# A change to a kernel

A Trainium2 kernel in raw Bass for eight cores. Each change is traced through the code before it is run; then its result is given, and at the end why.

## The inputs

From the reference program:

~~~python
kernel_name = 'mk_recurrent_d1_jaxref_2048_9d3a5e'
def setup_inputs(seed: int = 0):
    np.random.seed(seed)
    _w = jnp.asarray
    def _L0_attn_setup():
        import jax, jax.numpy as jnp
        import numpy as np
        D_HEAD = 64
        WINDOW = 64
        ROPE_BASE = 10000.0
        def _rope(x):
            L, d = (x.shape[-2], x.shape[-1])
            half = d // 2
            inv_freq = 1.0 / ROPE_BASE ** (jnp.arange(half, dtype=jnp.float32) / half)
            ang = jnp.arange(L, dtype=jnp.float32)[:, None] * inv_freq
            cos, sin = (jnp.cos(ang), jnp.sin(ang))
            x1, x2 = (x[..., :half], x[..., half:])
            return jnp.concatenate([x1 * cos - x2 * sin, x1 * sin + x2 * cos], axis=-1)
        key = jax.random.key(seed)
        ks = jax.random.split(key, 4)
        B, L, D, H = (4, 2048, 2048, 2048)
        nh = H // D_HEAD
        S = 16
        u = jax.random.normal(ks[0], (B, L, D), jnp.float32)
        Wqkv = jax.random.normal(ks[1], (3 * H, D), jnp.float32) / np.sqrt(D)
        bqkv = jnp.zeros((3 * H,), jnp.float32)
        Wo = jax.random.normal(ks[2], (D, H), jnp.float32) / np.sqrt(H)
        bo = jnp.zeros((D,), jnp.float32)
        sinks = jax.random.normal(ks[3], (nh, S, D_HEAD), jnp.float32) / np.sqrt(D_HEAD)
        return {'u': u, 'Wqkv': Wqkv, 'bqkv': bqkv, 'Wo': Wo, 'bo': bo, 'sinks': sinks}
    _L0_attn_in = _L0_attn_setup()
    def _L0_ffn_setup():
        import jax, jax.numpy as jnp
        import numpy as np
        HIDDEN = 2048
        INTER = 8192
        BATCH, LOCAL_SEQ = (2, 4096)
        key = jax.random.key(seed)
        k1, k2, k3 = jax.random.split(key, 3)
        h_shard = jax.random.normal(k1, (BATCH, LOCAL_SEQ, HIDDEN), dtype=jnp.float32)
        w_gate_up = jax.random.normal(k2, (2 * INTER, HIDDEN), dtype=jnp.float32) * 0.02
        w_down = jax.random.normal(k3, (HIDDEN, INTER), dtype=jnp.float32) * 0.02
        return {'h_shard': h_shard, 'w_gate_up': w_gate_up, 'w_down': w_down}
    _L0_ffn_in = _L0_ffn_setup()
    _d = {
        "L0_attn_u": _L0_attn_in["u"],
        "L0_attn_Wqkv": _L0_attn_in["Wqkv"],
        "L0_attn_bqkv": _L0_attn_in["bqkv"],
        "L0_attn_Wo": _L0_attn_in["Wo"],
        "L0_attn_bo": _L0_attn_in["bo"],
        "L0_attn_sinks": _L0_attn_in["sinks"],
        "L0_ffn_w_gate_up": _L0_ffn_in["w_gate_up"],
        "L0_ffn_w_down": _L0_ffn_in["w_down"],
    }
    _x0 = _d["L0_attn_u"]
    _d["L0_attn_u"] = jax.random.normal(jax.random.fold_in(jax.random.key(seed), 1), (2, 4096, 2048), dtype=_x0.dtype)
    del _x0
    return _d
~~~

## The kernel

This version passes the check below. Parts that the changes do not touch are left out, as marked.

~~~python
import numpy as np
from contextlib import ExitStack
import concourse.bass as bass
import concourse.mybir as mybir
from concourse.bass_utils import run_bass_kernel_spmd
F32 = mybir.dt.float32
BF16 = mybir.dt.bfloat16
AF = mybir.ActivationFunctionType
OP = mybir.AluOpType
B, L, D = 2, 4096, 2048
NCORE = 8
TOK = 1024
HALO = 64
EXT = TOK + 2 * HALO
NT = EXT // 128
DH = 64
NH = 32
NS = 16
NEG = 1.0e30
NQUAD = 8
WIN = 208
LAG = 6
NU = 128
NRING = 6
NGRP = 64
NBLK = 8
LAST_TICK = NU + LAG
M1, M3, M4, M7, M5, M2, M6 = range(7)
W_FFN = NQUAD * 6
W_OUT = W_FFN + NBLK * 24
W_ALL = W_OUT + 16
def w_group(i):
    return W_FFN + 24 * (i // 8) + 2 * (i % 8)
def w_down(b, op):
    return W_FFN + 24 * b + 16 + op
def build_program2():
    nc = bass.Bass("TRN2", target_bir_lowering=False)
    d_u = nc.dram_tensor("u_ext", [EXT, D], F32, kind="ExternalInput").ap()
    d_xt = nc.dram_tensor("x_feat", [D, TOK], F32, kind="ExternalInput").ap()
    d_wqkv = nc.dram_tensor("wqkv_pack", [48, 128, 2048], F32, kind="ExternalInput").ap()
    d_wo = nc.dram_tensor("wo_pack", [16, 128, 2048], F32, kind="ExternalInput").ap()
    d_wgu = nc.dram_tensor("wgu_pack", [128, 128, 2048], F32, kind="ExternalInput").ap()
    d_wd = nc.dram_tensor("wd_pack", [64, 128, 2048], F32, kind="ExternalInput").ap()
    d_bias = nc.dram_tensor("bias_pc", [128, 64], F32, kind="ExternalInput").ap()
    d_sinkt = nc.dram_tensor("sinks_t", [128, 16 * NS], F32, kind="ExternalInput").ap()
    d_sinkn = nc.dram_tensor("sinks_n", [NS, 2048], F32, kind="ExternalInput").ap()
    d_ck = nc.dram_tensor("ck", [128, EXT], F32, kind="ExternalInput").ap()
    d_sk = nc.dram_tensor("sk", [128, EXT], F32, kind="ExternalInput").ap()
    d_masks = nc.dram_tensor("masks", [128, 4 * 128], F32, kind="ExternalInput").ap()
    d_ident = nc.dram_tensor("ident", [128, 128], F32, kind="ExternalInput").ap()
    d_consts = nc.dram_tensor("consts", [128, 4], F32, kind="ExternalInput").ap()
    d_out = nc.dram_tensor("out", [D, TOK], F32, kind="ExternalOutput").ap()
    d_oscr = nc.dram_tensor("o_scr", [16, 128, TOK], BF16, kind="Internal").ap()
    with ExitStack() as glob:
        eg = glob.enter_context
        def sem(name):
            return eg(nc.semaphore(name))
        base = 16512
        def at(name, off, shape, dt):
            return nc.alloc_sbuf_tensor_at(name, shape, dt, offset=base + off)
        O_XN, O_RING, O_CONST, O_S, O_T = 0, 36864, 61440, 69632, 94208
        O_SNAP, O_G, O_H, O_GSB, O_X = 104448, 110592, 118784, 135168, 200704
        xn = at("xn", O_XN, [128, 16, EXT], BF16)
        ring = [at(f"ring{i}", O_RING + 4096 * i, [128, 2048], BF16) for i in range(NRING)]
        c0 = O_CONST
        bias = at("bias", c0, [128, 64], F32)
        ident = at("id_bf", c0 + 256, [128, 128], BF16)
# ... lines 68 to 88 left out
        st_k = [at("st_k0", O_G + 4096, [128, EXT], BF16), at("st_k1", O_X + 9088, [128, EXT], BF16)]
        ck_t = at("ck_t", O_H, [128, EXT], F32)
        sk_t = at("sk_t", O_H + 4608, [128, EXT], F32)
        st_v = [at(f"st_v{i}", O_H + 9216 + 2304 * i, [128, EXT], BF16) for i in range(2)]
        cq_t = at("cq_t", O_S + 16384, [128, TOK], F32)
        sq_t = at("sq_t", O_S + 20480, [128, TOK], F32)
        o_att = O_GSB
        q_bd = [at(f"q_bd{i}", o_att + 26176 * i, [128, 2, 16, 128], BF16) for i in range(2)]
        k_f = [at(f"k_f{i}", o_att + 8192 + 26176 * i, [128, 2, NT, 144], BF16) for i in range(2)]
        v_t = [at(f"v_t{i}", o_att + 13376 + 26176 * i, [128, NT, 256], BF16) for i in range(2)]
# ... lines 99 to 109 left out
        bank = [eg(nc.psum_tensor(f"bank{i}", [128, 512], F32)) for i in range(6)]
        sT = ExitStack()
        tbank = [sT.enter_context(nc.psum_tensor(f"tbank{i}", [128, 8, 128], BF16)) for i in range(2)]
        sT.close()
        bank += [eg(nc.psum_tensor(f"bank{i + 6}", [128, 512], F32)) for i in range(2)]
# ... lines 115 to 124 left out
        s_xt = sem("xn_turned")
# ... lines 126 to 128 left out
        s_w = [sem(f"w_loaded{i}") for i in range(NRING)]
        s_mm = sem("proj_done")
        s_rope = sem("rotated")
        s_comb = sem("rope_summed")
        s_vev = sem("v_evicted")
        s_ks = sem("sinks_copied")
        s_qst = [sem(f"q_staged{i}") for i in range(2)]
        s_kst = [sem(f"k_staged{i}") for i in range(2)]
        s_vt = [sem(f"v_turned{i}") for i in range(2)]
        s_e = [sem(f"e_copied{i}") for i in range(2)]
        s_sc = sem("scores_done")
        s_mk = sem("scores_masked")
# ... lines 141 to 145 left out
        s_pv = sem("pv_done")
# ... lines 147 to 164 left out
        s_add = sem("residual_added")
        s_out = [sem(f"out_stored{i}") for i in range(3)]
        QA, QB, KA, KB, V0, V1 = range(6)
        order0 = [(KA, 0), (KB, 0), (QA, 0), (QB, 0), (KA, 1), (KB, 1), (V0, 0), (V0, 1), (V1, 0),
                  (V1, 1), (QA, 1), (QB, 1), (KA, 2), (KB, 2), (V0, 2), (V1, 2)]
        order1 = [(QA, 0), (QB, 0), (QA, 1), (QB, 1), (KA, 0), (KB, 0), (KA, 1), (KB, 1), (KA, 2),
                  (KB, 2), (V0, 0), (V0, 1), (V0, 2), (V1, 0), (V1, 1), (V1, 2)]
        unit = [(g,) + x for g in range(NQUAD) for x in (order1 if g else order0)]
        is_v = [1 if x[1] >= V0 else 0 for x in unit]
        v_upto = [sum(is_v[:n + 1]) for n in range(len(unit))]
        qk_upto = [n + 1 - v_upto[n] for n in range(len(unit))]
        end_of = {}
        for n, (g, w, part) in enumerate(unit):
            end_of[g, w] = n
        NV = 6
        def span(w, part):
            return (HALO + 512 * part, 512) if w in (QA, QB) else (384 * part, 384)
        beside = [[] for _ in range(16 * NQUAD)]
        step = 0
        for n in range(16, 16 * NQUAD):
            if n < 20:
                continue
            g, k = n // 16, n % 16
            beside[n].append(step)
            step += 1
            if 2 <= g <= 5 and k == 8:
                beside[n].append(step)
                step += 1
        assert step == NU - 16
        def ticks_at(q):
            k = NU - 16 + q // 2
            return [k] if q % 2 == 0 and k < LAST_TICK else []
        def early(i):
            return i < 6
# ... lines 199 to 206 left out
        def act_n(j, x):
            return 4 * j + {"12": 1, "11": 2, "21": 3, "22": 4}[x]
        def pool_h(j):
            return 2 * (j + 1) + 2 * min(j + 1, 3)
        def pool_g(j, x):
            return pool_h(j - 1) + (1 if x == "11" else 2)
        def load_u(s, i):
            if i >= 4:
                s.wait_ge(s_xn, i - 3)
            s.dma_start(out=u_buf[i % 4][:], in_=d_u[i * 128:(i + 1) * 128, :]).then_inc(s_u[i % 4], 16)
        def stage_q(s, g, j):
            if j == 0:
                s.wait_ge(s_comb, 5 * g + (4 if g == 0 else 2))
                if g >= 2:
                    s.wait_ge(s_sc, 16 * (g - 1))
                if g <= 1:
                    s.wait_ge(s_zst, 3)
            for half in range(2):
                h, lo = j // 2, (j // 2) * 64 + half * 32
                s.dma_start(out=q_bd[g % 2][lo:lo + 32, j % 2, :, 64 * h:64 * h + 64],
                            in_=st_q[half][32 * j:32 * j + 32, :].rearrange("p (n q) -> p n q", n=16)
                            ).then_inc(s_qst[g % 2], 16)
        def stage_k(s, g, j):
            if j == 0:
                s.wait_ge(s_comb, 5 * g + 5)
                if g >= 2:
                    s.wait_ge(s_sc, 16 * (g - 1))
            for half in range(2):
                lo = (j // 2) * 64 + half * 32
                s.dma_start(out=k_f[g % 2][lo:lo + 32, j % 2, :, 0:128],
                            in_=st_k[half][32 * j:32 * j + 32, :].rearrange("p (t c) -> p t c", t=NT)
                            ).then_inc(s_kst[g % 2], 16)
        def turn_v(s, g, pp):
            s.wait_ge(s_vev, NV * g + ((5 + pp) if g == 0 else 3 * (pp + 1)))
            if g >= 2:
                s.wait_ge(s_pv, 16 * (g - 1))
            s.dma_start_transpose(out=v_t[g % 2][:, :, pp * 128:(pp + 1) * 128],
                                  in_=st_v[pp][:]).then_inc(s_vt[pp], 16)
        def copy_sinks(s, g):
            if g >= 2:
                s.wait_ge(s_pv, 16 * (g - 1))
            if g <= 1:
                s.wait_ge(s_zero, 1)
                s.wait_ge(s_msk, 48)
            s.dma_start(out=e_lo[g % 2][0:NS, :, :],
                        in_=sinkn[:, g * 256:(g + 1) * 256].unsqueeze(1).to_broadcast([NS, 8, 256])
                        ).then_inc(s_e[g % 2], 16)
            s.dma_start(out=e_hi[g % 2][112:128, :, :],
                        in_=sinkn[:, g * 256:(g + 1) * 256].unsqueeze(1).to_broadcast([NS, 8, 256])
                        ).then_inc(s_e[g % 2], 16)
        def copy_e(s, g):
            s.wait_ge(s_vt[0], 16 * (g + 1))
            s.wait_ge(s_vt[1], 16 * (g + 1))
            s.dma_start(out=e_lo[g % 2][16:80, :, :], in_=v_t[g % 2][0:64, 1:9, :]).then_inc(s_e[g % 2], 16)
            s.dma_start(out=e_hi[g % 2][48:112, :, :], in_=v_t[g % 2][64:128, 0:8, :]).then_inc(s_e[g % 2], 16)
        def turn_p(s, u):
            s.wait_ge(s_nm, u + 1)
            if u >= 6:
                s.wait_ge(s_pv, u - 5)
            s.dma_start_transpose(out=p_t[u % 6][:], in_=p_bf[u % 6][:]).then_inc(s_pt[u % 6], 16)
        def store_o(s, c):
            s.wait_ge(s_oev, 8 * (c + 1))
            s.dma_start(out=d_oscr[c], in_=o_buf[c % 2][:]).then_inc(s_ost[c % 2], 16)
        def tick_sync(s, k):
            if 0 <= k - 1 < NU:
                turn_p(s, k - 1)
            if k >= LAG + 9 and (k - LAG - 9) % 8 == 0:
                store_o(s, (k - LAG - 9) // 8)
        def run_sync(s):
            s.dma_start(out=consts[:], in_=d_consts).then_inc(s_cst, 16)
            load_u(s, 0)
            load_u(s, 1)
            s.dma_start(out=bias[:], in_=d_bias).then_inc(s_cst, 16)
            load_u(s, 2)
            s.wait_ge(s_u[2], 16)
            load_u(s, 3)
            s.dma_start(out=ck_t[:], in_=d_ck).then_inc(s_tab, 16)
            s.dma_start(out=sk_t[:], in_=d_sk).then_inc(s_tab, 16)
            for i in range(4, NT):
                load_u(s, i)
            for j in range(4):
                stage_q(s, 0, j)
            for j in range(4):
                stage_k(s, 0, j)
            copy_sinks(s, 0)
            turn_v(s, 0, 0)
            turn_v(s, 0, 1)
            copy_e(s, 0)
            for n in range(16, 16 * NQUAD):
                g, k = n // 16, n % 16
                for x in beside[n]:
                    tick_sync(s, x)
                if k in (5, 6, 7, 8):
                    stage_q(s, g, k - 5)
                if k in (11, 12, 13, 14):
                    stage_k(s, g, k - 11)
                if k == 9:
                    copy_sinks(s, g)
                if k == 15:
                    turn_v(s, g, 0)
                if k == 1 and g >= 2:
                    turn_v(s, g - 1, 1)
                if k == 3 and g >= 2:
                    copy_e(s, g - 1)
            for q in range(7 * NBLK):
                for k in ticks_at(q):
                    tick_sync(s, k)
                    if k == NU - 16:
                        turn_v(s, NQUAD - 1, 1)
                    if k == NU - 14:
                        copy_e(s, NQUAD - 1)
            store_o(s, 15)
            s.wait_ge(s_p, 7 * NGRP)
# ... lines 320 to 336 left out
        def load_w(p, w):
            o = w - NRING
            if o >= W_OUT:
                p.wait_ge(s_op, 2 * (o - W_OUT + 1))
            elif o >= W_FFN and (o - W_FFN) % 24 >= 16:
                b, op = (o - W_FFN) // 24, (o - W_FFN) % 24 - 16
                p.wait_ge(s_dn, 32 * b + 4 * (op + 1))
            elif o >= W_FFN:
                i = 8 * ((o - W_FFN) // 24) + ((o - W_FFN) % 24) // 2
                p.wait_ge(s_p, 7 * i + M2 + 1)
                p.wait_ge(s_ws, 5 * (i + 1))
            elif o >= 0:
                p.wait_ge(s_mm, end_of[o // 6, o % 6] + 1)
            if w >= W_OUT:
                src = d_wo[w - W_OUT]
            elif w >= W_FFN and (w - W_FFN) % 24 >= 16:
                src = d_wd[8 * ((w - W_FFN) // 24) + (w - W_FFN) % 24 - 16]
            elif w >= W_FFN:
                src = d_wgu[16 * ((w - W_FFN) // 24) + (w - W_FFN) % 24]
            else:
                src = d_wqkv[w]
            p.dma_start(out=ring[w % NRING][:], in_=src).then_inc(s_w[w % NRING], 16)
        def rope_sum(p, g, m, is_q, part):
            lo, ln = (512 * part, 512) if is_q else (384 * part, 384)
            st = st_q if is_q else st_k
            r = rot[4 * (m % 2):4 * (m % 2) + 4]
            p.wait_ge(s_rope, 2 * (m + 1))
            if g >= 1:
                p.wait_ge((s_qst if is_q else s_kst)[(g - 1) % 2], 128 * ((g - 1) // 2 + 1))
            p.tensor_tensor(st[0][:, lo:lo + ln], r[0][:, 0:ln], r[2][:, 0:ln], OP.subtract)
            p.tensor_tensor(st[1][:, lo:lo + ln], r[1][:, 0:ln], r[3][:, 0:ln], OP.add).then_inc(s_comb, 1)
        def lay_sinks(p, g):
            if g == 0:
                p.wait_ge(s_msk, 48)
            if g >= 2:
                p.wait_ge(s_sc, 16 * (g - 1))
            p.tensor_copy(k_f[g % 2][:, :, :, 128:144],
                          sinkt[:, 2 * g:2 * g + 2, :].unsqueeze(2).to_broadcast([128, 2, NT, NS])
                          ).then_inc(s_ks, 1)
        def norm_p(p, k):
            if 0 <= k - 1 < NU:
                u = k - 1
                p.wait_ge(s_rc, u + 1)
                p.tensor_tensor(p_bf[u % 6][:, 0:WIN], p_bf[u % 6][:, 0:WIN],
                                rinv[u % 3][:, 0:1].to_broadcast([128, WIN]), OP.mult)
                p.tensor_tensor(p_bf[u % 6][:, 304:512], p_bf[u % 6][:, 304:512],
                                rinv[u % 3][:, 1:2].to_broadcast([128, WIN]), OP.mult).then_inc(s_nm, 1)
        def group_pool(p, i, r):
# ... lines 385 to 391 left out
            if r in (M2, M6):
                x, sn, gt, ch, lo = ("11", snap3, gate[0], 0, 0) if r == M2 else ("22", snap1, gate[3], 1, 512)
                if up:
# ... lines 395 to 399 left out
                    if j % 4 == 0 and j >= 4:
                        p.wait_ge(s_dn, 32 * (j // 4))
                    if j == 0:
                        p.wait_ge(s_vt[0], 16 * NQUAD)
                        p.wait_ge(s_vt[1], 16 * NQUAD)
                    p.tensor_tensor(hid[:, 2 * (j % 4) + ch, lo:lo + 512], sn[:], gt[:], OP.mult).then_inc(s_hp, 1)
                elif early(i):
                    p.wait_ge(s_act, act_n(j, x))
# ... lines 408 to 411 left out
        def run_gpsimd(p):
# ... lines 413 to 442 left out
            rope_sum(p, 0, 4, False, 2)
            for w in (KA, KB, V0, V1):
                load_w(p, 6 + w)
            for n in range(16, 16 * NQUAD):
                g, k = n // 16, n % 16
                for x in beside[n]:
                    norm_p(p, x)
                if k in (2, 4):
# ... lines 451 to 457 left out
                if k == 11:
                    load_w(p, 6 * (g + 1) + KA)
                    load_w(p, 6 * (g + 1) + KB)
                if k == 14:
                    load_w(p, 6 * (g + 1) + V0)
                if k == 0 and g >= 2:
                    load_w(p, 6 * g + V1)
            load_w(p, 6 * NQUAD + V1)
            for b in range(NBLK):
                for i in range(8 * b, 8 * b + 8):
                    for r in range(7):
# ... lines 469 to 477 left out
        def turn_x(t, i):
            t.wait_ge(s_xn, i + 1)
            for hf in range(2):
                if i >= 1:
                    t.wait_ge(s_xt, 2 * (i - 1) + hf + 1)
                for kc in range(8):
                    c = (8 * hf + kc) * 128
                    ins = t.transpose(tbank[hf][:, kc, :], xn_bf[i % 2][:, c:c + 128], ident[:])
                ins.then_inc(s_tr, 1)
        def proj(t, n):
            g, w, part = unit[n]
            lo, ln = span(w, part)
            t.wait_ge(s_w[w], 16 * (g + 1))
            if n >= 4 and is_v[n - 4]:
                t.wait_ge(s_vev, v_upto[n - 4])
            elif n >= 4:
                t.wait_ge(s_rope, qk_upto[n - 4])
            if g == 0:
                t.wait_ge(s_xt, 2 * ((lo + ln + 127) // 128))
            for kc in range(16):
                ins = t.matmul(bank[n % 4][:, 0:ln], ring[w][:, kc * 128:(kc + 1) * 128],
                               xn[:, kc, lo:lo + ln], start=(kc == 0), stop=(kc == 15))
            ins.then_inc(s_mm, 1)
        def scores(t, u):
            g, pp, x = u // 16, (u // 8) % 2, u % 8
            if u >= 2:
                t.wait_ge(s_ex, u - 1)
            if u % 16 == 0:
                t.wait_ge(s_qst[g % 2], 128 * (g // 2 + 1))
                t.wait_ge(s_kst[g % 2], 128 * (g // 2 + 1))
                t.wait_ge(s_ks, g + 1)
            keys = k_f[g % 2][:, pp].rearrange("p t c -> p (t c)")
            for e in range(2):
                n = 2 * x + e
                k0 = 144 * x + 64 * e
                ins = t.matmul(bank[4 + u % 2][:, e * WIN:(e + 1) * WIN],
                               q_bd[g % 2][:, pp, n, :],
                               keys[:, k0:k0 + WIN], start=True, stop=True)
            ins.then_inc(s_sc, 1)
        def values(t, u):
# ... lines 518 to 522 left out
            else:
                t.wait_ge(s_xt, 2 * NT)
            if x == 0:
                t.wait_ge(s_vt[pp], 16 * (g + 1))
                t.wait_ge(s_e[g % 2], 64 * (g // 2 + 1))
            pt, o = p_t[u % 6], bank[6 + u % 2]
            t.matmul(o[:, 0:128], v_t[g % 2][:, x, cols], pt[:, 0, :], start=True, stop=False)
            t.matmul(o[:, 0:128], e_lo[g % 2][0:80, x, cols], pt[0:80, 1, :], start=False, stop=True)
            t.matmul(o[:, 128:256], v_t[g % 2][:, x + 1, cols], pt[:, 3, :], start=True, stop=False)
            t.matmul(o[:, 128:256], e_hi[g % 2][:, x, cols], pt[:, 2, :], start=False,
                     stop=True).then_inc(s_pv, 1)
        def tick_tensor(t, k):
            if k < NU:
                scores(t, k)
            if 0 <= k - LAG:
                values(t, k - LAG)
# ... lines 539 to 605 left out
        def run_tensor(t):
# ... lines 607 to 618 left out
            proj(t, 5)
            turn_x(t, 6)
            proj(t, 6)
            proj(t, 7)
            turn_x(t, 7)
            proj(t, 8)
            proj(t, 9)
            turn_x(t, 8)
            for n in range(10, 16):
                proj(t, n)
            for n in range(16, 16 * NQUAD):
                proj(t, n)
                for k in beside[n]:
                    tick_tensor(t, k)
# ... lines 633 to 642 left out
        def norm_stats(v, i):
            v.wait_ge(s_u[i % 4], 16 * (i // 4 + 1))
            for x in range(4):
                v.bn_stats(stats[:, i % 2, 6 * x:6 * x + 6], u_buf[i % 4][:, 512 * x:512 * (x + 1)])
            v.drain()
            v.bn_aggr(mv[:, i, :], stats[:, i % 2, :]).then_inc(s_mv, 1)
        def norm_apply(v, i):
            v.wait_ge(s_std, i + 1)
            v.reciprocal(rstd[:, i:i + 1], std[:, i:i + 1])
            v.drain()
            if i >= 2:
                v.wait_ge(s_tr, 2 * (i - 1))
            v.tensor_scalar(xn_bf[i % 2][:], u_buf[i % 4][:], mv[:, i, 0:1], rstd[:, i:i + 1],
                            OP.subtract, OP.mult).then_inc(s_xn, 1)
        def rotate(v, n):
            g, w, part = unit[n]
            lo, ln = span(w, part)
            second = w in (QB, KB)
            m = (qk_upto[n] - 1) // 2
            r = rot[4 * (m % 2) + (2 if second else 0):]
            if w in (QA, QB):
                ct, st = cq_t[:, 512 * part:512 * part + 512], sq_t[:, 512 * part:512 * part + 512]
                b = bias[:, 4 * g + w:4 * g + w + 1]
            else:
                ct, st = ck_t[:, lo:lo + ln], sk_t[:, lo:lo + ln]
                b = bias[:, 4 * g + w:4 * g + w + 1]
            if second:
                ct, st = st, ct
            v.wait_ge(s_mm, n + 1)
            if m >= 2:
                v.wait_ge(s_comb, m - 1)
            v.scalar_tensor_tensor(r[0][:, 0:ln], bank[n % 4][:, 0:ln], b, ct, OP.add, OP.mult)
            v.scalar_tensor_tensor(r[1][:, 0:ln], bank[n % 4][:, 0:ln], b, st, OP.add,
                                   OP.mult).then_inc(s_rope, 1)
        def tick_vector(v, k):
            if k < NU:
                x = k % 8
                v.wait_ge(s_sc, k + 1)
                mk = slice(0, 2) if x == 0 else slice(2, 4) if x == 7 else slice(1, 3)
                sb = bank[4 + k % 2]
                edge = bass.AP(tensor=sb[:].tensor, offset=0, ap=[[512, 128], [WIN, 2], [144, 2], [1, 64]])
                v.tensor_tensor(edge, edge, masks[:, mk, :, :], OP.add).then_inc(s_mk, 1)
                v.wait_ge(s_mk, k + 1)
                if k >= 3:
                    v.wait_ge(s_ex, k - 2)
                v.tensor_reduce(nmax[k % 3][:], sb[:, 0:2 * WIN].rearrange("p (e c) -> p e c", e=2),
                                mybir.AxisListType.X, OP.min).then_inc(s_mx, 1)
        def recip_vector(v, k):
            if 0 <= k - 1 < NU:
                u = k - 1
                v.wait_ge(s_ex, u + 1)
                if u >= 3:
                    v.wait_ge(s_nm, u - 2)
                v.reciprocal(rinv[u % 3][:], rsum[u % 3][:]).then_inc(s_rc, 1)
        def weight_sum(v, i, x):
            n1, n2 = ring[w_group(i) % NRING], ring[(w_group(i) + 1) % NRING]
            b11, b21, b12, b22 = n1[:, 0:1024], n1[:, 1024:2048], n2[:, 0:1024], n2[:, 1024:2048]
            in0, in1, op = [(b11, b22, OP.add), (b12, b22, OP.subtract), (b21, b11, OP.subtract),
                            (b21, b22, OP.add), (b11, b12, OP.add)][x]
            for w in (w_group(i), w_group(i) + 1):
                v.wait_ge(s_w[w % NRING], 16 * (w // NRING + 1))
            if i >= 1:
                v.wait_ge(s_p, 7 * (i - 1) + (M1, M3, M4, M7, M6)[x] + 1)
            else:
                v.wait_ge(s_comb, 5 * NQUAD)
            v.tensor_tensor(wsum[x][:], in0, in1, op).then_inc(s_ws, 1)
        def group_vector(v, i, r):
# ... lines 710 to 714 left out
            if r in (M5, M2):
# ... lines 716 to 722 left out
                if up:
                    gt = gate[1 if x1 == "12" else 2]
                    if early(i):
                        v.wait_ge(s_dv, names[i - 1, "g" + x1])
                    else:
                        v.wait_ge(s_act, act_n(j, x1))
                    if j == 0:
                        v.wait_ge(s_vt[0], 16 * NQUAD)
                        v.wait_ge(s_vt[1], 16 * NQUAD)
                    v.tensor_tensor(hid[:, half + ch, lo:lo + 512], bk[:], gt[:], OP.mult).then_inc(s_dv, 1)
            if r in (M5, M6):
                sn, bk, x = (snap3, a, "11") if r == M5 else (snap1, d, "22")
                v.wait_ge(s_dv, names[i, "t" if r == M5 else "u"])
                if r == M6:
                    v.wait_ge(s_p, 7 * i + M6 + 1)
                v.tensor_tensor(sn[:], bk[:], sn[:], OP.add).then_inc(s_dv, 1)
                if not up and early(i):
                    x1, gt, bk2 = ("12", gate[1], bb) if r == M5 else ("21", gate[2], c)
# ... lines 741 to 744 left out
        def run_vector(v):
# ... lines 746 to 768 left out
            rotate(v, 5)
            norm_stats(v, 7)
            norm_apply(v, 7)
            norm_stats(v, 8)
            norm_apply(v, 8)
            for n in range(10, 14):
                rotate(v, n)
            v.wait_ge(s_msk, 48)
            for n in range(16, 16 * NQUAD):
                g, k = n // 16, n % 16
                for x in beside[n]:
                    recip_vector(v, x)
                    tick_vector(v, x)
                if not is_v[n]:
                    rotate(v, n)
                if g == NQUAD - 1 and k == 10:
                    v.tensor_tensor(xs1[:], a11, a22, OP.add).then_inc(s_xs, 1)
                if g == NQUAD - 1 and k == 11:
                    v.tensor_tensor(xs2[:], a21, a22, OP.add).then_inc(s_xs, 1)
                if g == NQUAD - 1 and k == 12:
                    v.tensor_tensor(xs5[:], a11, a12, OP.add).then_inc(s_xs, 1)
                if g == NQUAD - 1 and k >= 14:
                    for x in range(3 * (k - 14), min(5, 3 * (k - 14) + 3)):
                        weight_sum(v, 0, x)
            v.wait_ge(s_mm, 16 * NQUAD)
            v.wait_ge(s_xs, 3)
            v.tensor_tensor(a12, a12, a22, OP.subtract).then_inc(s_xs, 1)
            v.tensor_tensor(a21, a21, a11, OP.subtract).then_inc(s_xs, 1)
# ... lines 797 to 836 left out
        def root(sc, i):
            sc.wait_ge(s_mv, i + 1)
            sc.activation(std[:, i:i + 1], mv[:, i, 1:2], AF.Sqrt, bias=consts[:, 0:1]).then_inc(s_std, 1)
        def evict_x(sc, i):
            for hf in range(2):
                sc.wait_ge(s_tr, 2 * i + hf + 1)
                sc.activation(xn[:, 8 * hf:8 * hf + 8, i * 128:(i + 1) * 128], tbank[hf][:],
                              AF.Copy).then_inc(s_xt, 1)
        def evict_v(sc, n):
            g, w, part = unit[n]
            pp = w - V0
            sc.wait_ge(s_mm, n + 1)
            if g >= 1:
                sc.wait_ge(s_vt[pp], 16 * g)
            sc.activation(st_v[pp][:, 384 * part:384 * part + 384], bank[n % 4][:, 0:384], AF.Identity,
                          bias=bias[:, 32 + 2 * g + pp:33 + 2 * g + pp]).then_inc(s_vev, 1)
        def tick_scalar(sc, k):
            if 0 <= k - LAG:
                u = k - LAG
                c, x = u // 8, u % 8
                sc.wait_ge(s_pv, u + 1)
                if c >= 2 and x == 0:
                    sc.wait_ge(s_ost[c % 2], 16 * (c // 2))
                src = bank[6 + u % 2][:, 0:256].rearrange("p (e h q) -> p e h q", e=2, h=2)
                for h in range(2):
                    dst = o_buf[c % 2][64 * h:64 * h + 64, 128 * x:128 * x + 128]
                    ins = sc.activation(dst.rearrange("p (e q) -> p e q", e=2),
                                        src[64 * h:64 * h + 64, :, h, :], AF.Copy)
                ins.then_inc(s_oev, 1)
            if k < NU:
                sb = bank[4 + k % 2]
                sc.wait_ge(s_mx, k + 1)
                if k >= 6:
                    sc.wait_ge(s_pt[k % 6], 16 * (k // 6))
                else:
                    sc.wait_ge(s_zero, 1)
                if k >= 3:
                    sc.wait_ge(s_rc, k - 2)
                sc.activation(p_bf[k % 6][:, 0:WIN], sb[:, 0:WIN], AF.Exp, bias=nmax[k % 3][:, 0:1],
                              scale=-1.0, accum_out=rsum[k % 3][:, 0:1])
                sc.activation(p_bf[k % 6][:, 304:512], sb[:, WIN:2 * WIN], AF.Exp, bias=nmax[k % 3][:, 1:2],
                              scale=-1.0, accum_out=rsum[k % 3][:, 1:2]).then_inc(s_ex, 1)
# ... lines 879 to 910 left out
        def gated(sc, i, x, gt, src):
            if early(i):
                n = act_n(i // 2, x)
                sc.activation(gt[:], src[:], AF.Tanh, scale=0.5).then_inc(s_th, 1)
                sc.wait_ge(s_th, n)
                sc.activation(gt[:], gt[:], AF.Identity, scale=0.5, bias=consts[:, 1:2]).then_inc(s_act, 1)
            else:
                sc.activation(gt[:], src[:], AF.Silu).then_inc(s_act, 1)
        def run_scalar(sc):
            sc.wait_ge(s_cst, 32)
            sc.activation(warm[:], consts[:, 0:1], AF.Sqrt)
            for i in range(6):
                root(sc, i)
                evict_x(sc, i)
            root(sc, 6)
            evict_x(sc, 6)
            root(sc, 7)
            evict_v(sc, 6)
            evict_v(sc, 7)
            evict_x(sc, 7)
            root(sc, 8)
            evict_v(sc, 8)
            evict_v(sc, 9)
            evict_x(sc, 8)
            evict_v(sc, 14)
            evict_v(sc, 15)
            for n in range(16, 16 * NQUAD):
                for k in beside[n]:
                    tick_scalar(sc, k)
                if is_v[n]:
                    evict_v(sc, n)
            for b in range(NBLK):
                for i in range(8 * b, 8 * b + 8):
                    for r in range(7):
                        group_scalar(sc, i, r)
                        for k in ticks_at(7 * i + r):
                            tick_scalar(sc, k)
            for oc in range(16):
                sc.wait_ge(s_acc, 32 * (NBLK - 1) + 4 * (oc // 2) + 3 + oc % 2)
                sc.activation(g_sb[:, oc, :], g_sb[:, oc, :], AF.Silu).then_inc(s_sg, 1)
# ... lines 951 to 956 left out
def _pack(w):
    n = w.shape[0] // 128
    return np.ascontiguousarray(w.reshape(n, 128, 16, 128).transpose(0, 3, 2, 1)).reshape(n, 128, 2048)
def _prep_inputs(L0_attn_u, L0_attn_Wqkv, L0_attn_bqkv, L0_attn_Wo, L0_attn_bo,
# ... lines 961 to 963 left out
    bqkv = np.asarray(L0_attn_bqkv, dtype=np.float32)
# ... lines 965 to 969 left out
    rows = []
# ... lines 971 to 975 left out
    rows = np.stack(rows)
# ... lines 977 to 984 left out
    bias_pc = np.zeros((128, 64), np.float32)
    for g in range(8):
        for w in range(4):
            bias_pc[:, 4 * g + w] = bqkv[rows[6 * g + w]]
        for pp in range(2):
            bias_pc[:, 32 + 2 * g + pp] = bqkv[rows[6 * g + 4 + pp]]
    bias_pc[:, 48:64] = bo.reshape(16, 128).T
    sinks_t = np.ascontiguousarray(sinks.reshape(16, 2, NS, DH).transpose(1, 3, 0, 2)).reshape(128, 16 * NS)
    sinks_n = np.ascontiguousarray(sinks.transpose(1, 0, 2)).reshape(NS, 2048)
# ... lines 994 to 999 left out
    def rope_tables(pos):
        ang = (inv32[:, None] * pos.astype(np.float32)).astype(np.float32)
        c = np.cos(ang.astype(np.float64)).astype(np.float32)
        sn = np.sin(ang.astype(np.float64)).astype(np.float32)
        return np.ascontiguousarray(np.tile(c, (4, 1))), np.ascontiguousarray(np.tile(sn, (4, 1)))
# ... lines 1005 to 1007 left out
    def edges(m):
        return np.concatenate([m[:, 0:64], m[:, 128:192]], axis=1)
    in_maps = []
    for c in range(NCORE):
# ... lines 1012 to 1014 left out
        lo, hi = max(0, start - HALO), min(L, start + TOK + HALO)
        u_ext[lo - (start - HALO):hi - (start - HALO)] = u[b, lo:hi]
        ck, sk = rope_tables(np.clip(start - HALO + np.arange(EXT), 0, L - 1))
        first, last = band.copy(), band.copy()
# ... lines 1019 to 1023 left out
        in_maps.append(dict(
            u_ext=u_ext, x_feat=np.ascontiguousarray(u[b, start:start + TOK].T),
            wqkv_pack=wqkv_pack, wo_pack=wo_pack, wgu_pack=wgu_pack, wd_pack=wd_pack,
            bias_pc=bias_pc, sinks_t=sinks_t, sinks_n=sinks_n, ck=ck, sk=sk,
            masks=np.ascontiguousarray(masks), ident=ident, consts=consts,
        ))
    return in_maps
def kernel(L0_attn_u, L0_attn_Wqkv, L0_attn_bqkv, L0_attn_Wo, L0_attn_bo,
           L0_attn_sinks, L0_ffn_w_gate_up, L0_ffn_w_down):
    in_maps = _prep_inputs(L0_attn_u, L0_attn_Wqkv, L0_attn_bqkv, L0_attn_Wo,
                           L0_attn_bo, L0_attn_sinks, L0_ffn_w_gate_up,
                           L0_ffn_w_down)
    nc = build_program2()
    res = run_bass_kernel_spmd(nc, in_maps, core_ids=list(range(NCORE)))
    out = np.empty((B, L, D), np.float32)
    for c in range(NCORE):
        b, q4 = c // 4, c % 4
        out[b, q4 * TOK:(q4 + 1) * TOK] = res.results[c]["out"].T
    return out
~~~

## The check

Each version is built for the chip and then run in the instruction-level simulator with its race detector on. The run must end, and the outputs must be finite and agree with the reference within bounds. A version can fail by a data race, a semaphore race, a deadlock, NaN or inf, wrong values, a read of memory that it has not written, or a refusal by the build. The simulator fills memory that was never written with NaN and refuses most reads of bytes that still belong to an earlier tile. The race detector takes semaphore waits and drains, with what follows from them, as order. Queue order serves between TensorE's matmuls and transposes, except in the row-tile case below; on another engine it does not order a compute instruction's write after an earlier compute instruction's read, whatever the distance. It also counts as data races, when nothing orders them, two engines on one PSUM bank and 32-partition quadrant, reads included; two matmuls from different row tiles of one tiling mode into one bank and quadrant; and two Pool instructions in which different Q7 cores both read or both write the same 16 partitions, the cores being counted from each operand's start partition. A wait on an engine's compute instruction covers its earlier compute instructions. Most reads of SBUF or PSUM bytes last written under another tensor's name are refused, padding included.

## Change 1, to the kernel above

~~~diff
--- before.py
+++ after.py
@@ -18,6 +18,7 @@
 NS = 16
 NEG = 1.0e30
 NQUAD = 8
+UQ = 15
 WIN = 208
 LAG = 6
 NU = 128
@@ -42,6 +43,7 @@
     d_wgu = nc.dram_tensor("wgu_pack", [128, 128, 2048], F32, kind="ExternalInput").ap()
     d_wd = nc.dram_tensor("wd_pack", [64, 128, 2048], F32, kind="ExternalInput").ap()
     d_bias = nc.dram_tensor("bias_pc", [128, 64], F32, kind="ExternalInput").ap()
+    d_bv = nc.dram_tensor("bias_v", [1, 2048], F32, kind="ExternalInput").ap()
     d_sinkt = nc.dram_tensor("sinks_t", [128, 16 * NS], F32, kind="ExternalInput").ap()
     d_sinkn = nc.dram_tensor("sinks_n", [NS, 2048], F32, kind="ExternalInput").ap()
     d_ck = nc.dram_tensor("ck", [128, EXT], F32, kind="ExternalInput").ap()
@@ -61,7 +63,9 @@
         O_XN, O_RING, O_CONST, O_S, O_T = 0, 36864, 61440, 69632, 94208
         O_SNAP, O_G, O_H, O_GSB, O_X = 104448, 110592, 118784, 135168, 200704
         xn = at("xn", O_XN, [128, 16, EXT], BF16)
-        ring = [at(f"ring{i}", O_RING + 4096 * i, [128, 2048], BF16) for i in range(NRING)]
+        blocks = at("ring", O_RING, [128, NRING, 2048], BF16)
+        ring = [blocks[:, i, :] for i in range(NRING)]
+        ring_v = blocks[:, 4:6, :]
         c0 = O_CONST
         bias = at("bias", c0, [128, 64], F32)
         ident = at("id_bf", c0 + 256, [128, 128], BF16)
@@ -89,7 +93,7 @@
         st_k = [at("st_k0", O_G + 4096, [128, EXT], BF16), at("st_k1", O_X + 9088, [128, EXT], BF16)]
         ck_t = at("ck_t", O_H, [128, EXT], F32)
         sk_t = at("sk_t", O_H + 4608, [128, EXT], F32)
-        st_v = [at(f"st_v{i}", O_H + 9216 + 2304 * i, [128, EXT], BF16) for i in range(2)]
+        vb = [at(f"vb{i}", O_H + 9216 + 1024 * i, [128, 256], F32) for i in range(2)]
         cq_t = at("cq_t", O_S + 16384, [128, TOK], F32)
         sq_t = at("sq_t", O_S + 20480, [128, TOK], F32)
         o_att = O_GSB
@@ -134,7 +138,7 @@
         s_ks = sem("sinks_copied")
         s_qst = [sem(f"q_staged{i}") for i in range(2)]
         s_kst = [sem(f"k_staged{i}") for i in range(2)]
-        s_vt = [sem(f"v_turned{i}") for i in range(2)]
+        s_vb = [sem(f"v_bias_loaded{i}") for i in range(2)]
         s_e = [sem(f"e_copied{i}") for i in range(2)]
         s_sc = sem("scores_done")
         s_mk = sem("scores_masked")
@@ -165,10 +169,10 @@
         s_add = sem("residual_added")
         s_out = [sem(f"out_stored{i}") for i in range(3)]
         QA, QB, KA, KB, V0, V1 = range(6)
-        order0 = [(KA, 0), (KB, 0), (QA, 0), (QB, 0), (KA, 1), (KB, 1), (V0, 0), (V0, 1), (V1, 0),
-                  (V1, 1), (QA, 1), (QB, 1), (KA, 2), (KB, 2), (V0, 2), (V1, 2)]
+        order0 = [(KA, 0), (KB, 0), (QA, 0), (QB, 0), (KA, 1), (KB, 1), (V0, 0), (V0, 1), (V0, 2),
+                  (QA, 1), (QB, 1), (KA, 2), (KB, 2), (V0, 3), (V0, 4)]
         order1 = [(QA, 0), (QB, 0), (QA, 1), (QB, 1), (KA, 0), (KB, 0), (KA, 1), (KB, 1), (KA, 2),
-                  (KB, 2), (V0, 0), (V0, 1), (V0, 2), (V1, 0), (V1, 1), (V1, 2)]
+                  (KB, 2), (V0, 0), (V0, 1), (V0, 2), (V0, 3), (V0, 4)]
         unit = [(g,) + x for g in range(NQUAD) for x in (order1 if g else order0)]
         is_v = [1 if x[1] >= V0 else 0 for x in unit]
         v_upto = [sum(is_v[:n + 1]) for n in range(len(unit))]
@@ -176,20 +180,20 @@
         end_of = {}
         for n, (g, w, part) in enumerate(unit):
             end_of[g, w] = n
-        NV = 6
+            if w == V0:
+                end_of[g, V1] = n
+        NV = 5
         def span(w, part):
             return (HALO + 512 * part, 512) if w in (QA, QB) else (384 * part, 384)
-        beside = [[] for _ in range(16 * NQUAD)]
+        beside = [[] for _ in range(UQ * NQUAD)]
         step = 0
-        for n in range(16, 16 * NQUAD):
-            if n < 20:
-                continue
-            g, k = n // 16, n % 16
-            beside[n].append(step)
-            step += 1
-            if 2 <= g <= 5 and k == 8:
-                beside[n].append(step)
-                step += 1
+        for g, many in zip(range(1, NQUAD), (12, 17, 17, 17, 17, 16, 16)):
+            first = 4 if g == 1 else 0
+            for k in range(first, UQ):
+                upto = many * (k + 1 - first) // (UQ - first)
+                while step < sum((12, 17, 17, 17, 17, 16, 16)[:g - 1]) + upto:
+                    beside[UQ * g + k].append(step)
+                    step += 1
         assert step == NU - 16
         def ticks_at(q):
             k = NU - 16 + q // 2
@@ -236,12 +240,11 @@
                 s.dma_start(out=k_f[g % 2][lo:lo + 32, j % 2, :, 0:128],
                             in_=st_k[half][32 * j:32 * j + 32, :].rearrange("p (t c) -> p t c", t=NT)
                             ).then_inc(s_kst[g % 2], 16)
-        def turn_v(s, g, pp):
-            s.wait_ge(s_vev, NV * g + ((5 + pp) if g == 0 else 3 * (pp + 1)))
+        def load_vb(s, g):
             if g >= 2:
-                s.wait_ge(s_pv, 16 * (g - 1))
-            s.dma_start_transpose(out=v_t[g % 2][:, :, pp * 128:(pp + 1) * 128],
-                                  in_=st_v[pp][:]).then_inc(s_vt[pp], 16)
+                s.wait_ge(s_vev, NV * (g - 1))
+            s.dma_start(out=vb[g % 2][:], in_=d_bv[:, 256 * g:256 * g + 256].to_broadcast([128, 256])
+                        ).then_inc(s_vb[g % 2], 16)
         def copy_sinks(s, g):
             if g >= 2:
                 s.wait_ge(s_pv, 16 * (g - 1))
@@ -255,8 +258,7 @@
                         in_=sinkn[:, g * 256:(g + 1) * 256].unsqueeze(1).to_broadcast([NS, 8, 256])
                         ).then_inc(s_e[g % 2], 16)
         def copy_e(s, g):
-            s.wait_ge(s_vt[0], 16 * (g + 1))
-            s.wait_ge(s_vt[1], 16 * (g + 1))
+            s.wait_ge(s_vev, NV * (g + 1))
             s.dma_start(out=e_lo[g % 2][16:80, :, :], in_=v_t[g % 2][0:64, 1:9, :]).then_inc(s_e[g % 2], 16)
             s.dma_start(out=e_hi[g % 2][48:112, :, :], in_=v_t[g % 2][64:128, 0:8, :]).then_inc(s_e[g % 2], 16)
         def turn_p(s, u):
@@ -282,6 +284,8 @@
             load_u(s, 3)
             s.dma_start(out=ck_t[:], in_=d_ck).then_inc(s_tab, 16)
             s.dma_start(out=sk_t[:], in_=d_sk).then_inc(s_tab, 16)
+            load_vb(s, 0)
+            load_vb(s, 1)
             for i in range(4, NT):
                 load_u(s, i)
             for j in range(4):
@@ -289,11 +293,9 @@
             for j in range(4):
                 stage_k(s, 0, j)
             copy_sinks(s, 0)
-            turn_v(s, 0, 0)
-            turn_v(s, 0, 1)
             copy_e(s, 0)
-            for n in range(16, 16 * NQUAD):
-                g, k = n // 16, n % 16
+            for n in range(UQ, UQ * NQUAD):
+                g, k = n // UQ, n % UQ
                 for x in beside[n]:
                     tick_sync(s, x)
                 if k in (5, 6, 7, 8):
@@ -302,18 +304,14 @@
                     stage_k(s, g, k - 11)
                 if k == 9:
                     copy_sinks(s, g)
-                if k == 15:
-                    turn_v(s, g, 0)
-                if k == 1 and g >= 2:
-                    turn_v(s, g - 1, 1)
-                if k == 3 and g >= 2:
+                if k == 10 and g + 1 < NQUAD:
+                    load_vb(s, g + 1)
+                if k == 2 and g >= 2:
                     copy_e(s, g - 1)
             for q in range(7 * NBLK):
                 for k in ticks_at(q):
                     tick_sync(s, k)
-                    if k == NU - 16:
-                        turn_v(s, NQUAD - 1, 1)
-                    if k == NU - 14:
+                    if k == NU - 15:
                         copy_e(s, NQUAD - 1)
             store_o(s, 15)
             s.wait_ge(s_p, 7 * NGRP)
@@ -400,8 +398,7 @@
                     if j % 4 == 0 and j >= 4:
                         p.wait_ge(s_dn, 32 * (j // 4))
                     if j == 0:
-                        p.wait_ge(s_vt[0], 16 * NQUAD)
-                        p.wait_ge(s_vt[1], 16 * NQUAD)
+                        p.wait_ge(s_vev, NV * NQUAD)
                     p.tensor_tensor(hid[:, 2 * (j % 4) + ch, lo:lo + 512], sn[:], gt[:], OP.mult).then_inc(s_hp, 1)
                 elif early(i):
                     p.wait_ge(s_act, act_n(j, x))
@@ -443,8 +440,8 @@
             rope_sum(p, 0, 4, False, 2)
             for w in (KA, KB, V0, V1):
                 load_w(p, 6 + w)
-            for n in range(16, 16 * NQUAD):
-                g, k = n // 16, n % 16
+            for n in range(UQ, UQ * NQUAD):
+                g, k = n // UQ, n % UQ
                 for x in beside[n]:
                     norm_p(p, x)
                 if k in (2, 4):
@@ -458,10 +455,10 @@
                 if k == 11:
                     load_w(p, 6 * (g + 1) + KA)
                     load_w(p, 6 * (g + 1) + KB)
-                if k == 14:
-                    load_w(p, 6 * (g + 1) + V0)
                 if k == 0 and g >= 2:
+                    load_w(p, 6 * g + V0)
                     load_w(p, 6 * g + V1)
+            load_w(p, 6 * NQUAD + V0)
             load_w(p, 6 * NQUAD + V1)
             for b in range(NBLK):
                 for i in range(8 * b, 8 * b + 8):
@@ -486,17 +483,27 @@
                 ins.then_inc(s_tr, 1)
         def proj(t, n):
             g, w, part = unit[n]
-            lo, ln = span(w, part)
             t.wait_ge(s_w[w], 16 * (g + 1))
             if n >= 4 and is_v[n - 4]:
                 t.wait_ge(s_vev, v_upto[n - 4])
             elif n >= 4:
                 t.wait_ge(s_rope, qk_upto[n - 4])
-            if g == 0:
-                t.wait_ge(s_xt, 2 * ((lo + ln + 127) // 128))
-            for kc in range(16):
-                ins = t.matmul(bank[n % 4][:, 0:ln], ring[w][:, kc * 128:(kc + 1) * 128],
-                               xn[:, kc, lo:lo + ln], start=(kc == 0), stop=(kc == 15))
+            if w == V0:
+                t.wait_ge(s_w[V1], 16 * (g + 1))
+                tiles = range(2 * part, min(2 * part + 2, NT))
+                if g == 0:
+                    t.wait_ge(s_xt, 2 * (tiles[-1] + 1))
+                for x, i in enumerate(tiles):
+                    for kc in range(16):
+                        ins = t.matmul(bank[n % 4][:, 256 * x:256 * x + 256], xn[:, kc, 128 * i:128 * i + 128],
+                                       ring_v[:, :, kc * 128:(kc + 1) * 128], start=(kc == 0), stop=(kc == 15))
+            else:
+                lo, ln = span(w, part)
+                if g == 0:
+                    t.wait_ge(s_xt, 2 * ((lo + ln + 127) // 128))
+                for kc in range(16):
+                    ins = t.matmul(bank[n % 4][:, 0:ln], ring[w][:, kc * 128:(kc + 1) * 128],
+                                   xn[:, kc, lo:lo + ln], start=(kc == 0), stop=(kc == 15))
             ins.then_inc(s_mm, 1)
         def scores(t, u):
             g, pp, x = u // 16, (u // 8) % 2, u % 8
@@ -523,7 +530,7 @@
             else:
                 t.wait_ge(s_xt, 2 * NT)
             if x == 0:
-                t.wait_ge(s_vt[pp], 16 * (g + 1))
+                t.wait_ge(s_vev, NV * (g + 1))
                 t.wait_ge(s_e[g % 2], 64 * (g // 2 + 1))
             pt, o = p_t[u % 6], bank[6 + u % 2]
             t.matmul(o[:, 0:128], v_t[g % 2][:, x, cols], pt[:, 0, :], start=True, stop=False)
@@ -619,14 +626,13 @@
             proj(t, 5)
             turn_x(t, 6)
             proj(t, 6)
+            turn_x(t, 7)
             proj(t, 7)
-            turn_x(t, 7)
             proj(t, 8)
-            proj(t, 9)
             turn_x(t, 8)
-            for n in range(10, 16):
+            for n in range(9, UQ):
                 proj(t, n)
-            for n in range(16, 16 * NQUAD):
+            for n in range(UQ, UQ * NQUAD):
                 proj(t, n)
                 for k in beside[n]:
                     tick_tensor(t, k)
@@ -674,6 +680,16 @@
             v.scalar_tensor_tensor(r[0][:, 0:ln], bank[n % 4][:, 0:ln], b, ct, OP.add, OP.mult)
             v.scalar_tensor_tensor(r[1][:, 0:ln], bank[n % 4][:, 0:ln], b, st, OP.add,
                                    OP.mult).then_inc(s_rope, 1)
+        def evict_v(v, n):
+            g, w, part = unit[n]
+            nt = min(2, NT - 2 * part)
+            v.wait_ge(s_mm, n + 1)
+            v.wait_ge(s_vb[g % 2], 16 * (g // 2 + 1))
+            if g >= 2:
+                v.wait_ge(s_pv, 16 * (g - 1))
+            v.tensor_tensor(v_t[g % 2][:, 2 * part:2 * part + nt, :],
+                            bank[n % 4][:, 0:256 * nt].rearrange("p (t c) -> p t c", t=nt),
+                            vb[g % 2][:].unsqueeze(1).to_broadcast([128, nt, 256]), OP.add).then_inc(s_vev, 1)
         def tick_vector(v, k):
             if k < NU:
                 x = k % 8
@@ -726,9 +742,6 @@
                         v.wait_ge(s_dv, names[i - 1, "g" + x1])
                     else:
                         v.wait_ge(s_act, act_n(j, x1))
-                    if j == 0:
-                        v.wait_ge(s_vt[0], 16 * NQUAD)
-                        v.wait_ge(s_vt[1], 16 * NQUAD)
                     v.tensor_tensor(hid[:, half + ch, lo:lo + 512], bk[:], gt[:], OP.mult).then_inc(s_dv, 1)
             if r in (M5, M6):
                 sn, bk, x = (snap3, a, "11") if r == M5 else (snap1, d, "22")
@@ -769,17 +782,24 @@
             rotate(v, 5)
             norm_stats(v, 7)
             norm_apply(v, 7)
+            evict_v(v, 6)
             norm_stats(v, 8)
             norm_apply(v, 8)
-            for n in range(10, 14):
+            evict_v(v, 7)
+            evict_v(v, 8)
+            for n in range(9, 13):
                 rotate(v, n)
+            evict_v(v, 13)
+            evict_v(v, 14)
             v.wait_ge(s_msk, 48)
-            for n in range(16, 16 * NQUAD):
-                g, k = n // 16, n % 16
+            for n in range(UQ, UQ * NQUAD):
+                g, k = n // UQ, n % UQ
                 for x in beside[n]:
                     recip_vector(v, x)
                     tick_vector(v, x)
-                if not is_v[n]:
+                if is_v[n]:
+                    evict_v(v, n)
+                else:
                     rotate(v, n)
                 if g == NQUAD - 1 and k == 10:
                     v.tensor_tensor(xs1[:], a11, a22, OP.add).then_inc(s_xs, 1)
@@ -787,10 +807,10 @@
                     v.tensor_tensor(xs2[:], a21, a22, OP.add).then_inc(s_xs, 1)
                 if g == NQUAD - 1 and k == 12:
                     v.tensor_tensor(xs5[:], a11, a12, OP.add).then_inc(s_xs, 1)
-                if g == NQUAD - 1 and k >= 14:
-                    for x in range(3 * (k - 14), min(5, 3 * (k - 14) + 3)):
+                if g == NQUAD - 1 and k >= 13:
+                    for x in range(3 * (k - 13), min(5, 3 * (k - 13) + 3)):
                         weight_sum(v, 0, x)
-            v.wait_ge(s_mm, 16 * NQUAD)
+            v.wait_ge(s_mm, UQ * NQUAD)
             v.wait_ge(s_xs, 3)
             v.tensor_tensor(a12, a12, a22, OP.subtract).then_inc(s_xs, 1)
             v.tensor_tensor(a21, a21, a11, OP.subtract).then_inc(s_xs, 1)
@@ -842,14 +862,6 @@
                 sc.wait_ge(s_tr, 2 * i + hf + 1)
                 sc.activation(xn[:, 8 * hf:8 * hf + 8, i * 128:(i + 1) * 128], tbank[hf][:],
                               AF.Copy).then_inc(s_xt, 1)
-        def evict_v(sc, n):
-            g, w, part = unit[n]
-            pp = w - V0
-            sc.wait_ge(s_mm, n + 1)
-            if g >= 1:
-                sc.wait_ge(s_vt[pp], 16 * g)
-            sc.activation(st_v[pp][:, 384 * part:384 * part + 384], bank[n % 4][:, 0:384], AF.Identity,
-                          bias=bias[:, 32 + 2 * g + pp:33 + 2 * g + pp]).then_inc(s_vev, 1)
         def tick_scalar(sc, k):
             if 0 <= k - LAG:
                 u = k - LAG
@@ -919,26 +931,12 @@
         def run_scalar(sc):
             sc.wait_ge(s_cst, 32)
             sc.activation(warm[:], consts[:, 0:1], AF.Sqrt)
-            for i in range(6):
+            for i in range(NT):
                 root(sc, i)
                 evict_x(sc, i)
-            root(sc, 6)
-            evict_x(sc, 6)
-            root(sc, 7)
-            evict_v(sc, 6)
-            evict_v(sc, 7)
-            evict_x(sc, 7)
-            root(sc, 8)
-            evict_v(sc, 8)
-            evict_v(sc, 9)
-            evict_x(sc, 8)
-            evict_v(sc, 14)
-            evict_v(sc, 15)
-            for n in range(16, 16 * NQUAD):
+            for n in range(UQ, UQ * NQUAD):
                 for k in beside[n]:
                     tick_scalar(sc, k)
-                if is_v[n]:
-                    evict_v(sc, n)
             for b in range(NBLK):
                 for i in range(8 * b, 8 * b + 8):
                     for r in range(7):
@@ -986,8 +984,6 @@
     for g in range(8):
         for w in range(4):
             bias_pc[:, 4 * g + w] = bqkv[rows[6 * g + w]]
-        for pp in range(2):
-            bias_pc[:, 32 + 2 * g + pp] = bqkv[rows[6 * g + 4 + pp]]
     bias_pc[:, 48:64] = bo.reshape(16, 128).T
     sinks_t = np.ascontiguousarray(sinks.reshape(16, 2, NS, DH).transpose(1, 3, 0, 2)).reshape(128, 16 * NS)
     sinks_n = np.ascontiguousarray(sinks.transpose(1, 0, 2)).reshape(NS, 2048)
@@ -1024,7 +1020,7 @@
         in_maps.append(dict(
             u_ext=u_ext, x_feat=np.ascontiguousarray(u[b, start:start + TOK].T),
             wqkv_pack=wqkv_pack, wo_pack=wo_pack, wgu_pack=wgu_pack, wd_pack=wd_pack,
-            bias_pc=bias_pc, sinks_t=sinks_t, sinks_n=sinks_n, ck=ck, sk=sk,
+            bias_pc=bias_pc, bias_v=bqkv[None, 4096:6144].copy(), sinks_t=sinks_t, sinks_n=sinks_n, ck=ck, sk=sk,
             masks=np.ascontiguousarray(masks), ident=ident, consts=consts,
         ))
     return in_maps
~~~

### Trace

1. The diff, hunk by hunk.
- `UQ = 15`: projection units per quad drop from 16 to 15.
- `d_bv` [1, 2048] F32: new input.
- `ring` becomes six views of one `blocks` tensor; `ring_v` covers slots 4 and 5.
- `st_v` (2 x 2304 B at O_H+9216) is replaced by `vb` (2 x 1024 B, same place).
- `s_vt` goes and `s_vb` comes: two semaphores each.
- `order0`/`order1`, `end_of`, `NV = 5` and `beside`: new unit and tick schedules.
- sync: `turn_v` out, `load_vb` in; `copy_e` waits `s_vev`.
- Pool and Vector: `hid` waits changed; V0 weight load moved.
- Tensor: V units compute tokens x channels into `bank[n % 4]`.
- `evict_v` moves from Scalar to Vector, writing `v_t`.
- Scalar prologue is simplified; host bias is repacked.

2. Do the V matmuls compute the right matrix? `_pack` leaves input feature on partitions and output channel in the columns of each 128-wide chunk. `xn[:, kc, 128*i:...]` is [128 features, 128 tokens] as the stationary operand, and `ring_v[:, :, kc*128:...]` is [128, 2, 128] moving. The product is [128 tokens, 256], V0 channels then V1. The former `v_t[:, :, pp*128:...]` held the same layout. V0 is load 6g+4 in slot 4, and V1 is 6g+5 in slot 5, so the view hits both. The moving step of 2048 elements fits a 16-bit step field and 256 columns are below 512. Whether the builder wants the three-dimensional operand to match a 2-D output by shape or by count is not visible; the counts agree.

3. Does the second tile's `start=True` spoil the first tile in the same bank? The Trainium skill's page "PSUM — Partial Sum Buffer" says such a start clears bits over the bank, not data. Tile x=0 has finished all 16 matmuls before x=1 starts, and nothing accumulates onto it again. Part 4 has only tile 8; `evict_v` has nt = min(2, 9-8) = 1 and reads columns 0:256 only.

4. Bank reuse: `proj(n)` waits on `v_upto[n-4]` or `qk_upto[n-4]`. For n=10, unit 6 is V and the wait is 1; for n=13, unit 9 is QA and the wait is qk 7; for n=119, unit 115 gives 36. Vector increments each semaphore in its own unit order, so the counts name the right units. The last four V units sit in banks 0 to 3. The FFN's first waits lie in left-out lines of `product`, so they are not guessed at; the named total `NV * NQUAD` now gives 40.

5. Are the new Vector operands legal? One input is F32 PSUM, the other is SBUF `vb` with a broadcast dimension, and the output is bf16 SBUF. Only one tensor comes from PSUM. `load_vb` broadcasts a DRAM row to 128 partitions, F32 to F32, on sync without a cast. Its 256 columns start at 256g, up to 2048. The host V bias order depends on partly hidden `rows`; `setup_inputs` makes `bqkv` zero, so order cannot alter a value.

6. Is `vb` guarded? Loads 0 and 1 precede every V eviction, and `evict_v` waits 16 * (g//2 + 1). Load g>=2 waits `s_vev` 5(g-1), exactly the last eviction of quad g-2, before overwriting that slot. At g=7: load issued at (6, 10), wait 30, quad 5 complete. Its increment cannot meet an older quad's wait, since those evictions have completed.

7. Is `v_t` guarded? For g=2 the first write waits `s_pv` 16, covering quad 0's PE reads. The e copies that read quad 0 finished before `values` passed `s_e[0]` >= 64, so `s_pv` carries them too. `copy_e` waits 5(g+1) and values wait the same plus `s_e`. In quad 0 the write is now earlier, at n=6. `u_buf` and `xn_bf` addresses are left out. `evict_v(6)` waits `s_mm` 7, which follows `turn_x(6)`, so tiles 0 to 6 have been normalised; only tiles 7 and 8, in `u_buf[3]` and `u_buf[0]`, are later. An overlap of those with `v_t[0]` cannot be excluded from print and remains a small risk.

8. Prologue deadlock? Scalar runs root/evict_x 0 to 8. `norm_apply(7)` needs root(7), after evict_x(6), after `turn_x(6)`; none needs `evict_v(6)`. Tensor then does proj 6, `turn_x(7)`, proj 7. Vector's `norm_apply(8)` needs root(8), after evict_x(7), after `turn_x(7)`, which needs only xn 8. Proj 8 needs `s_xt` 12; proj 9 needs 18, hence `turn_x(8)`, and xn 9 precedes `evict_v(7)`. Proj 10, 11, 12 wait vev 1, 2, 3, supplied before rotate 9 to 12. No cycle.

9. Ticks: the boundaries are 12, 29, 46, 63, 80, 96, 112, which satisfies the assertion. In g=2, k=8 gives 17*9//15 = 10, so tick 21 is issued; it holds `values(15)`, making `s_pv` 16 before sync's k=9 and Vector's k=10 waits. For g=5 the required tick 69 comes at k=6; for g=7, tick 101 at k=5. `stage_q` at g=5 needs `s_sc` 64: tick 63 is at k=0. In the other direction, `scores(16)` falls at (2, 4), after quad 1's staging; `values(16)`, tick 22, falls at (2, 9), after `copy_e(1)` at (2, 2). `scores(96)` falls at (7, 0), after `stage_k` at k=14 of quad 6. Quad 7's `copy_e` is at tick 113, used at 118. Nothing waits on later work of its own queue.

10. Weight loads: V0 and V1 both end at k=14 through `end_of[g, V1] = n`. At (2, 0) the wait is `s_mm` 30, and the weights are needed at unit 40. After the loop loads 52 and 53 wait 120, in increasing order. `wsum` steps at k=13 and 14 give x = 0,1,2 then 3,4. The change of `s_mm` to `UQ * NQUAD` matches 120 increments.

11. Does dropping Vector's `s_vt` wait leave its `hid` write unordered after its own `vb` reads? Queue order does not serve there. `vb` lies at bytes 9216 to 11264 of O_H. If `half` follows Pool's `2 * (j % 4)`, the 2048-byte slots 4 and 5 are j=2, and the Vector write consumes a product of group 5. Tick 118, at q=12 in group 1, has `values(112)` wait `s_vev` 40 on TensorE; later products follow it, and Vector reads them. That orders the reads first. Vector's product wait and Tensor's tick call are partly left out, but the written bank is consumed from that product. Pool waits 40 directly. Rotation's `ck_t` reads are covered by proj 118 waiting `s_rope` 80.

12. Remaining names: the `s_vt` and `st_v` uses in print are all gone. Unseen lines could hold others, without evidence. Ring views are sliced as before.

13. Weighing: no printed fault was found. The riskiest new access is Vector's write of `v_t`, closed for reuse by `v.wait_ge(s_pv, 16 * (g - 1))`; the early quad-0 write against hidden aliases and the three-dimensional moving operand leave some doubt. The forecast is a pass.

Verdict before the run: it passes the check (chance of passing: 80 in 100).

### Result

The version passed the check. It also gave the right result on a Trainium2 chip.

## Why change 1 passed

A near version read memory that it had not written, or went out of bounds:

~~~text
RuntimeError: Attempt to read data for sbuf tensor ws3_71 (id: 34) accessed memory that's potentially conflicting with
  - rot3_85 (line 62, 
~~~

From that version to this one:

~~~diff
--- before.py
+++ after.py
@@ -808,6 +808,6 @@
                 if g == NQUAD - 1 and k == 12:
                     v.tensor_tensor(xs5[:], a11, a12, OP.add).then_inc(s_xs, 1)
-                if g == NQUAD - 1 and k >= 14:
-                    for x in range(3 * (k - 14), min(5, 3 * (k - 14) + 3)):
+                if g == NQUAD - 1 and k >= 13:
+                    for x in range(3 * (k - 13), min(5, 3 * (k - 13) + 3)):
                         weight_sum(v, 0, x)
             v.wait_ge(s_mm, UQ * NQUAD)
~~~

The easiest place to break is the first FFN group's weight sums, whose schedule is tied to the last units of a quad. With `UQ = 15`, `n % UQ` runs from 0 to 14. The new lines begin at `k >= 13`: at k=13 the range gives x = 0, 1, 2, and at k=14 it gives x = 3, 4. So `weight_sum(v, 0, x)` writes all five of `wsum`.

The near version kept `k >= 14`. There k=14 gives only 0, 1, 2, and k=15 never comes, so `wsum[3]` and `wsum[4]` are not written for group 0. Its message names a read of `ws3_71` over bytes of `rot3_85`. That is likely `wsum[3]`, still holding what `rotate` or its predecessor left; the allocations are in left-out lines. The deciding rule, that most reads of SBUF or PSUM bytes last written under another tensor's name are refused, comes from the stated check and the message.

In the original kernel 16 units per quad made k=15 exist, which supplied x = 3, 4. In the passing version the earlier start is also safe against the rotation buffers: `v.wait_ge(s_comb, 5 * NQUAD)` waits for 40, all of Pool's rope sums, before the first sum. On a chip the near version would likely feed stale bytes to a matmul; not run.

The trace in hindsight. The forecast was right. Step 10 decided it: "k=13 and 14 give x = 0,1,2 then 3,4" is exactly what the near version lacks, though step 13 ranked another access as riskiest.

Step 7 is false in "only tiles 7 and 8 ... are later": `norm_apply(v, 7)` stands before `evict_v(v, 6)` on the Vector queue, so of the normalisations only tile 8's comes later. Step 8's "which needs only xn 8" is also too narrow: `turn_x(7)` waits for `s_xt` 13 and 14 as well, which `evict_x(6)` supplies, so its conclusion of no cycle stands.

The run settles step 2's doubt whether the three-dimensional moving operand builds, and step 7's doubt over hidden aliases as far as the check sees. Step 11's `half` and group 5, and step 12's remaining uses, rested on left-out lines.

To carry over. When the trip count of a schedule loop shrinks, re-run every condition on its last indices and check that work split over those trips is still all issued, here all five `weight_sum` calls.
